# A change to a kernel

A Trainium2 kernel in Tile. Each change is traced through the code before it is run; then its result is given, and at the end why.

## The inputs

From the reference program:

~~~python
kernel_name = 'mk_decoder_postln_d2_seqx_r4_f333b7'
~~~

The reference program's inputs, by name, type and shape:

~~~text
x: float32 [4, 512, 512]
ctx_1024: float32 [4, 512, 256]
fside_BxSx2_0: float32 [4, 512, 2]
L0_attn_Wq: float32 [512, 512]
L0_attn_bq: float32 [512]
L0_attn_Wk: float32 [512, 512]
L0_attn_bk: float32 [512]
L0_attn_Wv: float32 [512, 512]
L0_attn_bv: float32 [512]
L0_attn_Wo: float32 [512, 512]
L0_attn_bo: float32 [512]
L0_xattn_Wq: float32 [128, 256]
L0_xattn_bq: float32 [128]
L0_xattn_Wk: float32 [128, 256]
L0_xattn_bk: float32 [128]
L0_ffn_down_w: float32 [512, 256]
L0_ffn_down_b: float32 [256]
L0_ffn_up_w: float32 [256, 512]
L0_ffn_up_b: float32 [512]
L0_ffn_router_w: float32 [512, 8]
L0_ffn_router_b: float32 [8]
L0_ffn_shared_w1: float32 [256, 256]
L0_ffn_shared_b1: float32 [256]
L0_ffn_shared_w2: float32 [256, 256]
L0_ffn_shared_b2: float32 [256]
L0_ffn_core_w: float32 [512, 512]
L0_ffn_core_b: float32 [512]
L0_ffn_e0_w1: float32 [256, 256]
L0_ffn_e0_b1: float32 [256]
L0_ffn_e0_w2: float32 [256, 256]
L0_ffn_e0_b2: float32 [256]
L0_ffn_e1_w1: float32 [256, 512]
L0_ffn_e1_b1: float32 [512]
L0_ffn_e1_w2: float32 [512, 256]
L0_ffn_e1_b2: float32 [256]
L0_ffn_e2_w1: float32 [256, 768]
L0_ffn_e2_b1: float32 [768]
L0_ffn_e2_w2: float32 [768, 256]
L0_ffn_e2_b2: float32 [256]
L0_ffn_e3_w1: float32 [256, 1024]
L0_ffn_e3_b1: float32 [1024]
L0_ffn_e3_w2: float32 [1024, 256]
L0_ffn_e3_b2: float32 [256]
L0_ffn_e4_w1: float32 [256, 256]
L0_ffn_e4_b1: float32 [256]
L0_ffn_e4_w2: float32 [256, 256]
L0_ffn_e4_b2: float32 [256]
L0_ffn_e5_w1: float32 [256, 512]
L0_ffn_e5_b1: float32 [512]
L0_ffn_e5_w2: float32 [512, 256]
L0_ffn_e5_b2: float32 [256]
L0_ffn_e6_w1: float32 [256, 768]
L0_ffn_e6_b1: float32 [768]
L0_ffn_e6_w2: float32 [768, 256]
L0_ffn_e6_b2: float32 [256]
L0_ffn_e7_w1: float32 [256, 1024]
L0_ffn_e7_b1: float32 [1024]
L0_ffn_e7_w2: float32 [1024, 256]
L0_ffn_e7_b2: float32 [256]
L1_attn_Wqkv: float32 [512, 3072]
L1_attn_Wo: float32 [2048, 512]
L1_xattn_Wq: float32 [512, 512]
L1_xattn_Wkv: float32 [256, 1024]
L1_xattn_Wout: float32 [512, 512]
L1_xattn_bout: float32 [512]
L1_ffn_w_gate: float32 [2048, 512]
L1_ffn_w_up: float32 [2048, 512]
L1_ffn_w_down: float32 [512, 2048]
~~~

## The kernel

This version passes the check below. Parts that the changes do not touch are left out, as marked.

~~~python
from contextlib import ExitStack
import numpy as np
import concourse.bass as bass
import concourse.tile as tile
from concourse import mybir
# ... lines 6 to 11 stand in the diff
PSUM = bass.MemoryType.PSUM
P = 128
B, S, F = 4, 512, 512
T = B * S
CTX = 256
L = 256
HID = [256, 512, 768, 1024, 256, 512, 768, 1024]
N_EXP = len(HID)
COST_LAMBDA = 1e-07
H1 = 16
D1 = 128
INNER = 2048
LN_EPS = 1e-05
Q_EPS = 1e-05
MASK_NEG = -2.3819763e38
ROUND = 12582912.0
TWO_PI_HI = 6.28125
TWO_PI_LO = float(np.float64(2 * np.pi) - 6.28125)
# ... lines 30 to 36 stand in the diff
R_BV, R_BO, R_CORE, R_UP, R_OUT = range(5)
def _constants():
    c = np.zeros((P, N_CONST), np.float32)
    r = np.arange(P)
    c[r, C_ID + r] = 1.0
    c[r ^ 1, C_PERM + r] = 1.0
    c[:, C_MASK:C_MASK + P] = np.where(r[None, :] > r[:, None], np.float32(MASK_NEG), np.float32(0.0))
    e = np.arange(N_EXP)
    c[:, C_LT:C_LT + 64] = (e[None, :] < e[:, None]).astype(np.float32).reshape(1, 64)
    c[:, C_COST:C_COST + 8] = np.float32(COST_LAMBDA) * np.array([2 * L * h for h in HID], np.float32)
    c[:, C_EVEN] = (r // 16) % 2 == 0
    c[:, C_ODD] = (r // 16) % 2 == 1
    c[:, C_ROW0] = r % 32 == 16
    c[:, C_ROW1] = r % 32 == 0
    c[:, C_SEL:C_SEL + P] = r[:, None] % 32 == r[None, :] % 16
    half = 4
    freqs = np.float32(10000.0) ** (-np.arange(half, dtype=np.float32) / np.float32(half))
    f = freqs[(r % 8) // 2]
    c[:, C_FC] = f
# ... lines 56 to 70 stand in the diff
    wp = ctx.enter_context(tc.tile_pool(name="weights", bufs=10))
    xp = ctx.enter_context(tc.tile_pool(name="resid", bufs=1))
    cp = ctx.enter_context(tc.tile_pool(name="const", bufs=1))
# ... lines 74 to 79 stand in the diff
        pools.clear()
        for name, (bufs, space) in space_of.items():
            kind = {"space": PSUM} if space else {}
            pools[name] = held.enter_context(tc.tile_pool(name=name, bufs=bufs, **kind))
    WIDE = {"pp": (1, False), "ps_s": (3, True), "ps_t": (2, True), "ps_m": (3, True)}
    ctx.callback(held.close)
    V, A, G, PE = nc.vector, nc.scalar, nc.gpsimd, nc.tensor
    def act(tag, free, bufs=1, dtype=F32):
        return ap.tile([P, *free], dtype, tag=tag, name=tag, bufs=bufs)
    def tmp(dtype=F32):
        return tp.tile([P, 512], dtype, tag="tmp", name="tmp")
    def small(n, tag, bufs=2):
        return sp.tile([P, n], F32, tag=tag, name=tag, bufs=bufs)
    def prob(tag, free, bufs, dtype=F32):
        return pools["pp"].tile([P, *free], dtype, tag=tag, name=tag, bufs=bufs)
    def pss():
        return pools["ps_s"].tile([P, 512], F32, tag="s", name="ps_s")
    def pst(dtype=F32):
        if "ps_t" not in pools:
            return psm(dtype)
        return pools["ps_t"].tile([P, 512], dtype, tag="t", name="ps_t")
    def psm(dtype=F32):
        return pools["ps_m"].tile([P, 512], dtype, tag="m", name="ps_m")
    def psb():
        return pools["ps_b"].tile([P, 2, 512], F32, tag="b", name="ps_b")
    def weight(free=(2048,), dtype=F32):
        return wp.tile([P, *free], dtype, tag="w", name="w")
    def load(src, free):
        w = weight(free)
        nc.sync.dma_start(w, src)
        return w
    def rows(w):
        return w.rearrange("(k p) n -> p k n", p=P)
    def tk(t):
        return slice(t * P, (t + 1) * P)
    def cols(b):
        return slice(b * S, (b + 1) * S)
    def mm(ps, lhs, rhs):
        n = len(lhs)
        for i, (x, y) in enumerate(zip(lhs, rhs)):
            PE.matmul(ps, lhsT=x, rhs=y, start=(i == 0), stop=(i == n - 1))
    kc = cp.tile([P, N_CONST], F32, tag="kc", name="kc")
    nc.sync.dma_start(kc, a["k_cols"])
    bc = cp.tile([P, N_COLS], F32, tag="bc", name="bc")
    nc.sync.dma_start(bc, a["b_cols"])
    pos_of = cp.tile([2 * B, P], F32, tag="pos_of", name="pos_of")
    nc.sync.dma_start(pos_of, a["k_pos"])
    ident = kc[:, C_ID:C_ID + P]
    perm = kc[:, C_PERM:C_PERM + P]
    causal_mask = kc[:, C_MASK:C_MASK + P]
    identb = cp.tile([P, P], BF16, tag="identb", name="identb")
    V.tensor_copy(identb, ident)
    ones = cp.tile([P, P], F32, tag="ones", name="ones")
    G.memset(ones, 1.0)
    def bias_row(i):
        t = ap.tile([P, 512], F32, tag="bias", name="bias", bufs=2)
        nc.sync.dma_start(t, a["b_rows"][i].partition_broadcast(P))
        return t
    def load_xt(b):
        xt = act("xT", [4, S])
        nc.sync.dma_start(xt, rows(a["xT"])[:, :, cols(b)])
        return xt
    xt0 = load_xt(0)
    w_q = load(rows(a["L0_attn_Wq"]), (4, F))
    w_k = load(rows(a["L0_attn_Wk"]), (4, F))
    w_v = load(rows(a["L0_attn_Wv"]), (4, F))
    bv = bias_row(R_BV)
    w_o = load(rows(a["L0_attn_Wo"]), (4, F))
    bo = bias_row(R_BO)
    X = []
    for t in range(T // P):
        x = xp.tile([P, F], F32, tag=f"x{t}", name=f"x{t}")
        nc.sync.dma_start(x, a["x"][tk(t), :])
        X.append(x)
    w_x0 = weight((2, 2, P))
    nc.sync.dma_start(w_x0[:, 0], rows(a["L0_xattn_WqT"]))
    nc.sync.dma_start(w_x0[:, 1], rows(a["L0_xattn_WkT"]))
    def layernorm(b):
        mv = small(8, "mv")
        for i in range(4):
            st = sp.tile([P, 6], F32, tag="bn", name="bn")
            V.bn_stats(st, X[4 * b + i])
            V.bn_aggr(mv[:, 2 * i:2 * i + 2], st)
        rstd = small(4, "rstd")
        A.activation(rstd, mv.rearrange("p (t s) -> p t s", s=2)[:, :, 1], AF.Sqrt, bias=LN_EPS)
        V.reciprocal(rstd, rstd)
        for i in range(4):
            x = X[4 * b + i]
            V.tensor_scalar(x, x, mv[:, 2 * i:2 * i + 1], rstd[:, i:i + 1], ALU.subtract, ALU.mult)
    def transposed(b):
        xt = act("xT", [4, S])
        for k in range(4):
            pt = pst()
            for t in range(4):
                PE.transpose(pt[:, tk(t)], X[4 * b + t][:, tk(k)], ident)
            if k % 2:
                V.tensor_copy(xt[:, k, :], pt)
            else:
                A.copy(xt[:, k, :], pt)
        return xt
    def softmax_scores(q, k, causal=False):
        ps, sums, nmax = [], small(4, "sums", 3), small(4, "nmax", 3)
# ... lines 182 to 193 left out
    def softmax_transposed(scored, causal=False):
        ps, sums = scored
# ... lines 196 to 200 left out
        for c in range(4):
            lo = c if causal else 0
            pt = pst()
# ... lines 204 to 212 left out
    def pipelined(heads, first, second):
        held = None
        for h in heads:
            got = first(h)
            if held is not None:
                second(*held)
            held = (h, got)
        second(*held)
    def add_projection(b, lhs, rhs):
        for t in range(4):
            ps = psm()
            mm(ps, [x[:, tk(t)] for x in lhs], rhs)
            V.tensor_tensor(X[4 * b + t], X[4 * b + t], ps, ALU.add)
    def chunks(w):
        return [w[:, k, :] for k in range(w.shape[1])]
    def l0_attn(xt0):
        open_pools({"pp": (1, False), "ps_s": (4, True), "ps_t": (2, True), "ps_m": (2, True)})
        scale = 1.0 / float(np.sqrt(8.0))
        pairs = [(b, m) for b in range(B) for m in range(4)]
        st, qk, acc, soft, turned = {"xt": xt0}, {}, {}, {}, {}
# ... lines 233 to 271 left out
        def normalise(n, qi):
            probs, sums, _ = soft[n]
# ... lines 274 to 277 left out
        def turn(n, qi, i):
            if (n, i) not in turned:
                turned[n, i] = prob(f"PT{i}", [4, S], 1)
            p, pt = soft[n][0][qi, i], pst()
            for c in range(4):
                PE.transpose(pt[:, tk(c)], p[:, tk(c)], ident)
            dst = turned[n, i][:, :, tk(qi)]
            src = pt.rearrange("p (c q) -> p c q", c=4)
            if i:
                A.copy(dst, src)
            else:
                V.tensor_copy(dst, src)
        def values(n):
# ... lines 291 to 294 left out
            for c in range(4):
                for i in range(2):
                    h = 2 * m + i
                    PE.matmul(av[half(i), :], lhsT=st["v"][:, c, 64 * h:64 * h + 64],
                              rhs=turned[n, i][:, c, :], start=(c == 0), stop=(c == 3))
            A.copy(st["ft"][:, m, :], av)
            del turned[n, 0], turned[n, 1], soft[n]
        N = len(pairs)
        for n in range(2):
            for step in range(4):
                project(n, step)
# ... lines 306 to 311 left out
        for n, (b, m) in enumerate(pairs):
            for step in range(4):
                turn(n, step, 0)
                if n + 1 < N:
                    scores(n + 1, step)
                turn(n, step, 1)
                if n + 2 < N:
                    project(n + 2, step)
                if n + 1 < N and step:
                    normalise(n + 1, step - 1)
            if m == 1 and b + 1 < B:
                st["xt"] = load_xt(b + 1)
            values(n)
            if n + 1 < N:
                normalise(n + 1, 3)
            if m == 3:
                if b + 1 < B:
                    prep_values(b + 1)
                add_projection(b, chunks(st["ft"]), chunks(w_o))
                layernorm(b)
    l0_attn(xt0)
    open_pools(WIDE)
    def load_ctx(b):
        c = prob("ctx", [2, S], 1)
        nc.sync.dma_start(c, rows(a["ctxT"])[:, :, cols(b)])
        return c
    def l0_xattn(b):
        c = load_ctx(b)
        q, k = prob("q", [S], 3), prob("k", [S], 3)
        ps = psm()
        mm(ps, chunks(w_x0[:, 0]), chunks(c))
        V.tensor_scalar(q, ps, bc[:, B_XQ:B_XQ + 1], None, ALU.add)
        ps = psm()
        mm(ps, chunks(w_x0[:, 1]), chunks(c))
        A.activation(k, ps, AF.Identity, bias=bc[:, B_XK:B_XK + 1])
        scored = softmax_scores(q, k)
        xt = transposed(b)
# ... lines 349 to 362 left out
        pos = ap.tile([2 * B, S], F32, tag="bias", name="pos", bufs=2)
        for b in range(B):
            nc.sync.dma_start(pos[2 * b:2 * b + 2, :], a["posT"][:, cols(b)])
        ps = psm()
        PE.matmul(ps, lhsT=pos_of, rhs=pos, start=True, stop=True)
        sine(turns[0], ps, kc[:, C_FC:C_FC + 1], float(np.pi / 2))
        sine(turns[1], ps, kc[:, C_FS:C_FS + 1], 0.0)
    def load_ffn0():
        core = load(rows(a["L0_ffn_core_w"]), (4, F))
# ... lines 372 to 374 left out
        nc.sync.dma_start(down, rows(a["L0_ffn_down_w"]))
        nc.sync.dma_start(up, rows(a["L0_ffn_up_w"]))
        rw = cp.tile([P, 4, N_EXP], F32, tag="rw", name="rw")
        nc.sync.dma_start(rw, rows(a["L0_ffn_router_w"]))
        rb = cp.tile([P, N_EXP], F32, tag="rb", name="rb")
        nc.sync.dma_start(rb, a["L0_ffn_router_b"].partition_broadcast(P))
        return core, down, up, rw, rb
    def load_expert(e):
        name = f"L0_ffn_e{e}" if e < N_EXP else "L0_ffn_shared"
        hid = HID[e] if e < N_EXP else L
        n1, n2 = 2 * hid, hid // P * L
        if n1 + n2 <= 2048:
            w = weight()
            w1, w2 = w[:, :n1], w[:, n1:n1 + n2]
        else:
            w1, w2 = weight()[:, :n1], weight()[:, :n2]
        w1 = w1.rearrange("p (k n) -> p k n", k=2)
        w2 = w2.rearrange("p (k n) -> p k n", n=L)
        nc.sync.dma_start(w1, rows(a[name + "_w1"]))
        nc.sync.dma_start(w2, rows(a[name + "_w2"]))
        return w1, w2
    core_w, down_w, up_w, rw, rb = load_ffn0()
    order = [N_EXP, *range(N_EXP)]
# ... lines 398 to 552 stand in the diff
            V.scalar_tensor_tensor(y[0:64], ps[64:128], scale, sin[64:128], ALU.mult, ALU.mult)
            V.scalar_tensor_tensor(y[64:128], ps[0:64], scale, sin[0:64], ALU.mult, ALU.mult)
            G.tensor_tensor(dst, x, y, ALU.add)
        heads = [(b, h) for b in range(B) for h in range(H1)]
        st, qs, ks, ps_q, ps_sm = {}, {}, {}, {}, {}
        def prep_values(b):
            v = prob("v", [4, F], 1)
            for t in range(4):
                ps = psm()
                mm(ps, [st["xt"][:, k, tk(t)] for k in range(4)], chunks(wv))
                A.copy(v[:, t, :], ps)
            st["v"] = v
        def keys(n):
            b, h = heads[n]
            if h % 4 == 0:
                ps = psm()
                mm(ps, [wk[:, k, tk(h // 4)] for k in range(4)], chunks(st["xt"]))
                ks[b, h // 4] = prob("k", [S], 3)
                rope(ks[b, h // 4], ps, 1.0)
# ... lines 572 to 593 left out
        def normalise(n, qi):
            probs, sums, _ = ps_sm[n]
# ... lines 596 to 598 left out
        def turn(n, c):
            probs = ps_sm[n][0]
            pt = pst()
            for qi in range(c, 4):
                PE.transpose(pt[:, tk(qi)], probs[qi][:, tk(c)], ident)
            sb = prob("PT", [S], 6)
            if c % 2:
                V.tensor_copy(sb[:, c * P:], pt[:, c * P:])
            else:
                A.copy(sb[:, c * P:], pt[:, c * P:])
            return sb
# ... lines 610 to 633 left out
        for n, (b, h) in enumerate(heads):
# ... lines 635 to 637 left out
            for i in range(4):
                qi = 3 - i
                if n + 1 < N:
                    scores(n + 1, qi)
                if n + 2 < N:
                    queries(n + 2, i)
                pts.append(turn(n, i))
                if n + 1 < N and i:
                    normalise(n + 1, qi + 1)
            values(n, pts)
            if n + 1 < N:
# ... lines 649 to 654 stand in the diff
                layernorm(b)
                if b + 1 < B:
                    prep_values(b + 1)
    quant = {}
    EARLY, MIDDLE, LATE = range(3)
    def quantized(plan, name, n, sums_at, rounds_at):
        src = rows(a[name])
        per = 2048 // n
        got = {}
        def chunk(c):
            got["w"] = load(src[:, per * c:per * (c + 1), :], (per, n))
        def half(w, i):
            return w.rearrange("p k n -> p (k n)")[:, 1024 * i:1024 * i + 1024]
        def add_up(c, i):
            if c == 0 and i == 0:
                got["part"] = small(8, "part", 1)
            V.tensor_reduce(got["part"][:, 2 * c + i:2 * c + i + 1], half(got["w"], i), AX.X, ALU.add,
                            apply_absolute_value=True)
        def scale_of():
            row = small(1, "one", 8)
            V.tensor_reduce(row, got["part"], AX.X, ALU.add)
            ps = pst()
            PE.matmul(ps[:, :1], lhsT=ones, rhs=row, start=True, stop=True)
            scale = cp.tile([P, 1], F32, tag=f"ws_{name}", name="ws")
            V.tensor_scalar(scale, ps[:, :1], 1.0 / (F * INNER), Q_EPS, ALU.mult, ALU.add)
            got["inv"] = cp.tile([P, 1], F32, tag=f"wi_{name}", name="wi")
            V.reciprocal(got["inv"], scale)
            wq = got["wq"] = [weight((2 * per, n), BF16) for _ in range(2)]
# ... lines 683 to 695 left out
    def l1_xattn():
        even, odd = kc[:, C_EVEN:C_EVEN + 1], kc[:, C_ODD:C_ODD + 1]
        mask = (even, odd)
        one_row = (kc[:, C_ROW0:C_ROW0 + 1], kc[:, C_ROW1:C_ROW1 + 1])
        st, qk, pts, avs, kept, vv, maxes = {}, {}, {}, {}, {}, [], []
        def strip(i):
            return slice(32 * i, 32 * i + 32)
        def load_batch(b):
            own = weight((4, S))
# ... lines 705 to 713 left out
        def turn_residual(b, k):
            if k == 0:
                st["xt"] = act("xT", [4, S])
            pt = psm()
# ... lines 718 to 739 left out
        def rotate(what):
            cos, sin = st["rope"]
# ... lines 742 to 758 left out
        def row_maxes(g, qi, half, s):
            at = maxes[g % 2][:, qi, :].rearrange("p (i c) -> p i c", c=32)
            V.tensor_reduce(at[:, 2 * half:2 * half + 2, 16 * (1 - g % 2)], s, AX.X, ALU.max, negate=True)
        def turn_maxes(g):
            pt, q = psm(), qk["q", g]
# ... lines 764 to 792 left out
        def invert_sums():
            pt = psm()
# ... lines 795 to 797 left out
            of = pt.rearrange("p (q i u c) -> p q i u c", q=4, u=2, c=16)
# ... lines 799 to 855 left out
        for name, n, steps in (("L1_ffn_gateT", INNER, (2, 19)), ("L1_ffn_upT", INNER, (35, 52)),
                               ("L1_ffn_downT", F, (68, 110))):
            quantized(plan, name, n, *steps)
        def begin(i):
# ... lines 860 to 874 left out
        def run():
# ... lines 876 to 883 left out
            N = 32 * B
            for step in range(min(x for x, _ in todo), max(x for x, _ in todo) + 1):
                ahead, now, past = step + 5, step, step - 1
                for half in range(2):
                    if 0 <= ahead < N:
                        s1 = psb()
                        first_pass(ahead // 4, ahead % 4, half, s1)
                    if 0 <= now < N:
                        s2 = psb()
                        second_pass(now // 4, now % 4, 1 - half, s2)
                    if 0 <= ahead < N:
                        row_maxes(ahead // 4, ahead % 4, half, s1)
                    if 0 <= now < N:
                        exponentials(now // 4, now % 4, 1 - half, s2)
                    if half == 0:
                        for f, args in todo.get((step, EARLY), ()):
                            f(*args)
                        if 0 <= past < N:
                            values(past // 4, past % 4)
                        for f, args in todo.get((step, MIDDLE), ()):
                            f(*args)
                for f, args in todo.get((step, LATE), ()):
# ... lines 906 to 912 stand in the diff
        wg, sg = quant["L1_ffn_gateT"]
        wu, su = quant["L1_ffn_upT"]
        wd, sd = quant["L1_ffn_downT"]
        def quantize(x, scratch, xq, s):
            V.tensor_reduce(s, x, AX.X, ALU.max, apply_absolute_value=True)
            V.tensor_scalar(s, s, 1.0 / 127.0, Q_EPS, ALU.mult, ALU.add)
            inv = small(1, "one", 8)
            V.reciprocal(inv, s)
            V.tensor_scalar(scratch, x, inv, ROUND, ALU.mult, ALU.add)
            A.activation(xq, scratch, AF.Copy, bias=-ROUND)
        def flipped(dst, src, n):
            for c in range(n // 4):
                pt = pst(BF16)
                for i in range(4):
                    PE.transpose(pt[:, tk(i)], src[:, tk(4 * c + i)], identb)
                V.tensor_copy(dst[:, 4 * c:4 * c + 4, :], pt.rearrange("p (k n) -> p k n", k=4))
        def first(t):
            s = small(1, "one", 8)
            xq, xqt = tmp(BF16), prob("q", [4, P], 3, BF16)
            quantize(X[t], tmp(), xq, s)
            flipped(xqt, xq, 4)
            gs, us = small(1, "one", 8), small(1, "one", 8)
            V.tensor_tensor(gs, s, sg, ALU.mult)
            V.tensor_tensor(us, s, su, ALU.mult)
            h = [prob("P", [512], 8) for _ in range(4)]
            for n in range(4):
                pg, pu = pss(), psm()
                nn = slice(512 * n, 512 * n + 512)
                mm(pg, chunks(xqt), [w[:, nn] for w in wg])
                mm(pu, chunks(xqt), [w[:, nn] for w in wu])
                g = tmp()
                A.activation(g, pg, AF.Silu, scale=gs)
                V.scalar_tensor_tensor(h[n], pu, us, g, ALU.mult, ALU.mult)
            return h
        def second(t, h):
            part, s, inv = small(4, "part4"), small(1, "one", 8), small(1, "one", 8)
            for n in range(4):
                V.tensor_reduce(part[:, n:n + 1], h[n], AX.X, ALU.max, apply_absolute_value=True)
            V.tensor_reduce(s, part, AX.X, ALU.max)
            V.tensor_scalar(s, s, 1.0 / 127.0, Q_EPS, ALU.mult, ALU.add)
            V.reciprocal(inv, s)
            hq = prob("v", [4, 512], 1, BF16)
            for n in range(4):
                V.tensor_scalar(h[n], h[n], inv, ROUND, ALU.mult, ALU.add)
                A.activation(hq[:, n, :], h[n], AF.Copy, bias=-ROUND)
            hqt = act("attnT", [16, P], dtype=BF16)
            flipped(hqt, hq.rearrange("p n c -> p (n c)"), 16)
            po = psm()
            mm(po, chunks(hqt), wd)
            ds = small(1, "one", 8)
            V.tensor_tensor(ds, s, sd, ALU.mult)
            V.scalar_tensor_tensor(X[t], po, ds, X[t], ALU.mult, ALU.add)
            if t % 4 == 3:
                layernorm(t // 4)
                for i in range(4):
                    nc.sync.dma_start(out[tk(t - 3 + i), :], X[t - 3 + i])
        pipelined(range(T // P), first, second)
    l1_ffn()
def _layout(inp):
    f = {k: np.asarray(v) for k, v in inp.items()}
    d = {"x": f["x"].reshape(T, F)}
    d["xT"] = d["x"].T
    d["ctxT"] = f["ctx_1024"].reshape(T, CTX).T
    d["posT"] = f["fside_BxSx2_0"].reshape(T, 2).T
    for n in ("Wq", "Wk", "Wv", "Wo"):
        d[f"L0_attn_{n}"] = f[f"L0_attn_{n}"]
    d["L0_xattn_WqT"], d["L0_xattn_WkT"] = f["L0_xattn_Wq"].T, f["L0_xattn_Wk"].T
    for n in ("down_w", "up_w", "router_w", "router_b", "shared_w1", "shared_w2", "core_w"):
        d[f"L0_ffn_{n}"] = f[f"L0_ffn_{n}"]
    for e in range(N_EXP):
        for n in ("w1", "w2"):
            d[f"L0_ffn_e{e}_{n}"] = f[f"L0_ffn_e{e}_{n}"]
    for n in ("L1_attn_Wqkv", "L1_attn_Wo", "L1_xattn_Wq", "L1_xattn_Wkv", "L1_xattn_Wout"):
        d[n] = f[n]
    for n in ("gate", "up", "down"):
        d[f"L1_ffn_{n}T"] = f[f"L1_ffn_w_{n}"].T
    along = [f["L0_attn_bq"], f["L0_attn_bk"], f["L0_xattn_bq"], f["L0_xattn_bk"], f["L0_ffn_down_b"]]
    along += [f[f"L0_ffn_e{e}_b1"] for e in range(N_EXP)] + [f["L0_ffn_shared_b1"]]
# ... lines 991 to 996 stand in the diff
def build(arrays):
    import concourse.bacc as bacc
    nc = bacc.Bacc("TRN2", target_bir_lowering=False, num_devices=1)
    args = {k: nc.dram_tensor(f"in_{k}", v.shape, mybir.dt.from_np(v.dtype), kind="ExternalInput").ap()
            for k, v in arrays.items()}
    out = nc.dram_tensor("out_0", (T, F), F32, kind="ExternalOutput").ap()
    with tile.TileContext(nc) as tc:
        decoder_kernel(tc, args, out)
    return nc
def kernel(**inputs):
# ... lines 1007 to 1010 left out
    return r.results[0]["out_0"].reshape(B, S, F)
~~~

## The check

Each version is built for the chip and then run in the instruction-level simulator with its race detector on. The run must end, and the outputs must be finite and agree with the reference within bounds. A version can fail by a data race, a semaphore race, a deadlock, NaN or inf, wrong values, a read of memory that it has not written, or a refusal by the build. The simulator fills memory that was never written with NaN and refuses most reads of bytes that still belong to an earlier tile. Tile gives a tile its slot at its first write; tiles of one tag take their slots in the order in which the code first writes them, while other ready work may be reordered; a deadlock over slots is found when the kernel is built. The race detector takes semaphore waits and drains, with what follows from them, as order. Queue order serves between TensorE's matmuls and transposes, except in the row-tile case below; on another engine it does not order a compute instruction's write after an earlier compute instruction's read, whatever the distance. It also counts as data races, when nothing orders them, two engines on one PSUM bank and 32-partition quadrant, reads included; two matmuls from different row tiles of one tiling mode into one bank and quadrant; and two Pool instructions in which different Q7 cores both read or both write the same 16 partitions, the cores being counted from each operand's start partition. A wait on an engine's compute instruction covers its earlier compute instructions. Most reads of SBUF or PSUM bytes last written under another tensor's name are refused, padding included.

## Change 1, to the kernel above

~~~diff
--- before.py
+++ after.py
@@ -6,6 +6,7 @@
 from concourse._compat import with_exitstack
 F32 = mybir.dt.float32
 BF16 = mybir.dt.bfloat16
+I32 = mybir.dt.int32
 AF = mybir.ActivationFunctionType
 ALU = mybir.AluOpType
 AX = mybir.AxisListType
@@ -30,7 +31,9 @@
 PI_IN = 3.1415925
 C_ID, C_PERM, C_MASK, C_LT, C_COST, C_EVEN, C_ODD, C_FC, C_FS, C_B2W, C_ROW0, C_ROW1, C_SEL = (
     0, 128, 256, 384, 448, 456, 457, 458, 459, 460, 461, 462, 463)
-N_CONST = 591
+C_BELOW, C_BASE = 591, 719
+N_CONST = 727
+ROOM, BLOCK, MORE = T, 512, 384
 B_Q, B_K, B_XQ, B_XK, B_DOWN, B_E1 = 0, 4, 8, 9, 10, 12
 N_HCH = sum(HID) // P
 N_COLS = B_E1 + N_HCH + L // P
@@ -56,15 +59,15 @@
     c[:, C_FS] = np.where(r % 2 == 0, -f, f)
     c[:N_EXP, C_B2W] = 1.0
     c[N_EXP, C_B2W] = 0.1
-    sel8 = np.zeros((N_EXP, N_EXP, P), np.float32)
-    sel8[e, e, :] = 1.0
+    c[:, C_BELOW:C_BELOW + P] = r[:, None] < r[None, :]
+    c[:, C_BASE:C_BASE + N_EXP] = e * ROOM
     pos_of = np.zeros((2 * B, P), np.float32)
     pos_of[2 * (r // 32) + (r % 16) // 8, r] = 1.0
     fr = np.float32(1.0) / np.float32(10000.0) ** (np.arange(0, D1, 2, dtype=np.float32) / np.float32(D1))
     ang = np.arange(S, dtype=np.float32)[None, :] * fr[:, None]
     cos, sin = np.cos(ang), np.sin(ang)
     rope = np.stack([np.concatenate([cos, cos]), np.concatenate([sin, -sin])]).astype(np.float32)
-    return {"k_cols": c, "k_sel8": sel8.reshape(N_EXP, N_EXP * P), "k_pos": pos_of, "k_rope": rope}
+    return {"k_cols": c, "k_pos": pos_of, "k_rope": rope}
 @with_exitstack
 def decoder_kernel(ctx: ExitStack, tc: tile.TileContext, a: dict, out: bass.AP):
     nc = tc.nc
@@ -74,6 +77,7 @@
     ap = ctx.enter_context(tc.tile_pool(name="act", bufs=1))
     tp = ctx.enter_context(tc.tile_pool(name="tmp", bufs=4))
     sp = ctx.enter_context(tc.tile_pool(name="small", bufs=2))
+    dp = ctx.enter_context(tc.tile_pool(name="lists", bufs=1, space=bass.MemoryType.DRAM))
     pools, held = {}, ExitStack()
     def open_pools(space_of):
         held.close()
@@ -398,155 +402,298 @@
     experts = {e: load_expert(e) for e in order[:2]}
     for b in range(B):
         l0_xattn(b)
-    def gates(b, xt, gt):
+    def l0_ffn():
+        hidden_of = dp.tile([N_EXP * ROOM, L], F32, tag="hidden", name="hidden")
+        result_of = dp.tile([N_EXP * ROOM, L], F32, tag="result", name="result")
+        slots = [cp.tile([P, T // P], I32, tag=f"slot{k}", name="slot") for k in range(2)]
+        share = [cp.tile([P, T // P], F32, tag=f"share{k}", name="share") for k in range(2)]
+        run = cp.tile([P, N_EXP], F32, tag="run", name="run")
+        counts = cp.tile([P, 12], I32, tag="counts", name="counts")
+        cub, ub = bias_row(R_CORE), bias_row(R_UP)
+        b_down = prob("ctx", [2, S], 1).rearrange("p k n -> p (k n)")[:, :L]
+        nc.sync.dma_start(b_down, a["b_down"].partition_broadcast(P))
+        G.tensor_tensor(cub, cub, ub, ALU.add)
+        G.memset(run, 0.0)
+        b1g = cp.tile([P, N_HCH], F32, tag="b1g", name="b1g")
+        A.activation(b1g, bc[:, B_E1:B_E1 + N_HCH], AF.Gelu)
+        gh, shared = [weight(), weight()], [weight(), weight()]
+        base = {e: B_E1 + sum(HID[:e]) // P for e in range(N_EXP + 1)}
+        st, rt, scatters, now = {}, {}, [], {}
         def t48(m):
             return sp.tile([P, 4, N_EXP], F32, tag=f"t48_{m}", name="t48", bufs=1)
         def along(x):
             return x.unsqueeze(2).to_broadcast([P, 4, N_EXP])
-        ps = psm()
-        lg = t48(0)
-        for t in range(4):
-            mm(ps[:, 8 * t:8 * t + 8], [xt[:, k, tk(t)] for k in range(4)], chunks(rw))
-        V.tensor_tensor(lg, ps[:, :32].rearrange("p (t e) -> p t e", t=4),
-                        rb.unsqueeze(1).to_broadcast([P, 4, N_EXP]), ALU.add)
-        V.tensor_tensor(lg, lg, kc[:, C_COST:C_COST + 8].unsqueeze(1).to_broadcast([P, 4, N_EXP]),
-                        ALU.subtract)
-        mx, sm = small(4, "mx", 1), small(4, "sm", 1)
-        V.tensor_reduce(mx, lg, AX.X, ALU.max)
-        V.tensor_tensor(lg, lg, along(mx), ALU.subtract)
-        A.activation(lg, lg, AF.Exp)
-        V.tensor_reduce(sm, lg, AX.X, ALU.add)
-        V.reciprocal(sm, sm)
-        p = t48(1)
-        V.tensor_tensor(p, lg, along(sm), ALU.mult)
-        above, ties = (tmp()[:, :256].rearrange("p (t e j) -> p t e j", t=4, e=8) for _ in range(2))
-        pj = p.unsqueeze(2).to_broadcast([P, 4, 8, 8])
-        pe = p.unsqueeze(3).to_broadcast([P, 4, 8, 8])
-        lower = kc[:, C_LT:C_LT + 64].rearrange("p (e j) -> p e j", e=8)
-        V.tensor_tensor(ties, pj, pe, ALU.is_equal)
-        V.tensor_tensor(ties, ties, lower.unsqueeze(1).to_broadcast([P, 4, 8, 8]), ALU.mult)
-        V.tensor_tensor(above, pj, pe, ALU.is_gt)
-        V.tensor_tensor(above, above, ties, ALU.add)
-        rank, first, second = t48(2), t48(3), t48(4)
-        V.tensor_reduce(rank, above, AX.X, ALU.add)
-        V.tensor_scalar(first, rank, 0.0, None, ALU.is_equal)
-        V.tensor_scalar(second, rank, 1.0, None, ALU.is_equal)
-        p1, p2 = small(4, "p1", 1), small(4, "p2", 1)
-        V.tensor_tensor(lg, first, p, ALU.mult)
-        V.tensor_reduce(p1, lg, AX.X, ALU.add)
-        V.tensor_tensor(lg, second, p, ALU.mult)
-        V.tensor_reduce(p2, lg, AX.X, ALU.add)
-        e2, g1 = small(4, "e2", 1), small(4, "g1", 1)
-        V.tensor_tensor(e2, p2, p1, ALU.subtract)
-        A.activation(e2, e2, AF.Exp)
-        V.tensor_scalar(g1, e2, 1.0, None, ALU.add)
-        V.reciprocal(g1, g1)
-        V.tensor_tensor(e2, e2, g1, ALU.mult)
-        V.tensor_tensor(first, first, along(g1), ALU.mult)
-        V.tensor_tensor(second, second, along(e2), ALU.mult)
-        V.tensor_tensor(first, first, second, ALU.add)
-        pt = pst()
-        for t in range(4):
-            PE.transpose(pt[:N_EXP, tk(t)], first[:, t, :], ident)
-        V.tensor_copy(gt[:, cols(b)], pt[:N_EXP, :])
-    def l0_ffn():
-        cub, ub = bias_row(R_CORE), bias_row(R_UP)
-        G.tensor_tensor(cub, cub, ub, ALU.add)
-        b1g = cp.tile([P, N_HCH], F32, tag="b1g", name="b1g")
-        A.activation(b1g, bc[:, B_E1:B_E1 + N_HCH], AF.Gelu)
-        gh = [weight(), weight()]
-        acc = [weight(), weight()]
-        gt = pools["pp"].tile([N_EXP, T], F32, tag="v", name="gt", bufs=1)
-        for b in range(B):
-            xt = transposed(b)
+        def rows_of(i):
+            return gh[i // 8][:, L * (i % 8):L * (i % 8) + L]
+        def hidden(b):
+            xt = st["xt"] = transposed(b)
+            for t in (0, 2):
+                ps = psm()
+                for u in range(2):
+                    mm(ps[:, L * u:L * u + L], [xt[:, k, tk(t + u)] for k in range(4)], chunks(down_w))
+                i = 4 * b + t
+                g = gh[i // 8][:, L * (i % 8):L * (i % 8) + 2 * L]
+                V.tensor_tensor(g.rearrange("p (u n) -> p u n", u=2), ps.rearrange("p (u n) -> p u n", u=2),
+                                b_down.unsqueeze(1).to_broadcast([P, 2, L]), ALU.add)
+                A.activation(g, g, AF.Gelu)
+            gx = st["gx", b] = prob("v", [4, S], 1) if b == 2 else act("attnT", [4, S])
+            A.activation(gx, xt, AF.Gelu)
+        def logits(b):
+            ps, lg, xt = psm(), t48(0), st["xt"]
+            for t in range(4):
+                mm(ps[:, 8 * t:8 * t + 8], [xt[:, k, tk(t)] for k in range(4)], chunks(rw))
+            V.tensor_tensor(lg, ps[:, :32].rearrange("p (t e) -> p t e", t=4),
+                            rb.unsqueeze(1).to_broadcast([P, 4, N_EXP]), ALU.add)
+            V.tensor_tensor(lg, lg, kc[:, C_COST:C_COST + 8].unsqueeze(1).to_broadcast([P, 4, N_EXP]),
+                            ALU.subtract)
+            mx, sm = small(4, "mx", 1), small(4, "sm", 1)
+            V.tensor_reduce(mx, lg, AX.X, ALU.max)
+            V.tensor_tensor(lg, lg, along(mx), ALU.subtract)
+            A.activation(lg, lg, AF.Exp)
+            V.tensor_reduce(sm, lg, AX.X, ALU.add)
+            V.reciprocal(sm, sm)
+            p = t48(1)
+            V.tensor_tensor(p, lg, along(sm), ALU.mult)
+            above, ties = (tmp()[:, :256].rearrange("p (t e j) -> p t e j", t=4, e=8) for _ in range(2))
+            pj = p.unsqueeze(2).to_broadcast([P, 4, 8, 8])
+            pe = p.unsqueeze(3).to_broadcast([P, 4, 8, 8])
+            lower = kc[:, C_LT:C_LT + 64].rearrange("p (e j) -> p e j", e=8)
+            V.tensor_tensor(ties, pj, pe, ALU.is_equal)
+            V.tensor_tensor(ties, ties, lower.unsqueeze(1).to_broadcast([P, 4, 8, 8]), ALU.mult)
+            V.tensor_tensor(above, pj, pe, ALU.is_gt)
+            V.tensor_tensor(above, above, ties, ALU.add)
+            rank, first, second = t48(2), t48(3), t48(4)
+            V.tensor_reduce(rank, above, AX.X, ALU.add)
+            V.tensor_scalar(first, rank, 0.0, None, ALU.is_equal)
+            V.tensor_scalar(second, rank, 1.0, None, ALU.is_equal)
+            both, before = t48(5), t48(6)
+            V.tensor_tensor(both, first, second, ALU.add)
+            V.tensor_copy(before[:, 0, :], run)
+            for t in range(3):
+                V.tensor_tensor(before[:, t + 1, :], before[:, t, :], both[:, t, :], ALU.add)
+            V.tensor_tensor(run, before[:, 3, :], both[:, 3, :], ALU.add)
+            rt[b] = first, second, both, before
+            p1, p2 = small(4, "p1", 1), small(4, "p2", 1)
+            V.tensor_tensor(lg, first, p, ALU.mult)
+            V.tensor_reduce(p1, lg, AX.X, ALU.add)
+            V.tensor_tensor(lg, second, p, ALU.mult)
+            V.tensor_reduce(p2, lg, AX.X, ALU.add)
+            g1, e2 = (x[:, 4 * b:4 * b + 4] for x in share)
+            V.tensor_tensor(e2, p2, p1, ALU.subtract)
+            A.activation(e2, e2, AF.Exp)
+            V.tensor_scalar(g1, e2, 1.0, None, ALU.add)
+            V.reciprocal(g1, g1)
+            V.tensor_tensor(e2, e2, g1, ALU.mult)
+        def send(b):
+            first, second, both, before = rt.pop(b)
+            ps, place = pst(), t48(0)
+            flat = [x.rearrange("p t e -> p (t e)") for x in (both, before)]
+            mm(ps[:, :32], [kc[:, C_BELOW:C_BELOW + P], ones], flat)
+            V.tensor_tensor(place, ps[:, :32].rearrange("p (t e) -> p t e", t=4),
+                            kc[:, C_BASE:C_BASE + 8].unsqueeze(1).to_broadcast([P, 4, N_EXP]), ALU.add)
+            for mask, slot in zip((first, second), slots):
+                at = small(4, "at")
+                V.tensor_tensor(mask, mask, place, ALU.mult)
+                V.tensor_reduce(at, mask, AX.X, ALU.add)
+                V.tensor_copy(slot[:, 4 * b:4 * b + 4], at)
+            for i in range(4 * b, 4 * b + 4):
+                for slot in slots:
+                    s = G.indirect_dma_start(out=hidden_of[:], out_offset=bass.IndirectOffsetOnAxis(
+                        ap=slot[:, i:i + 1], axis=0), in_=rows_of(i), in_offset=None).ins
+                    for other in scatters:
+                        tc.declare_no_dep(s, other, reason="every token has rows of its own")
+                    scatters.append(s)
+            if b == B - 1:
+                ps = pst()
+                PE.matmul(ps[:, :N_EXP], lhsT=ones, rhs=run, start=True, stop=True)
+                each = counts.rearrange("p (n c) -> p n c", c=3)
+                pairs = ps[:, :N_EXP].rearrange("p (n c) -> p n c", c=2)
+                most = small(4, "most", 1)
+                V.tensor_reduce(most, pairs, AX.X, ALU.max)
+                V.tensor_copy(each[:, :, 0], most)
+                V.tensor_copy(each[:, :, 1:3], pairs)
+        def core(b):
+            add_projection(b, chunks(st.pop(("gx", b))), chunks(core_w))
+        def products(e, n, x, col, sink):
+            w1, w2 = experts[e]
+            nj = w2.shape[1]
+            def first(j):
+                c = base[e] + j
+                ps = psm()
+                mm(ps[:, :n], [w1[:, k, tk(j)] for k in range(2)], x)
+                h, hg = prob("q", [S], 3), prob("k", [S], 3)
+                A.activation(h[:, :n], ps[:, :n], AF.Gelu, bias=bc[:, c:c + 1])
+                if e < N_EXP:
+                    V.tensor_scalar(hg[:, :n], h[:, :n], b1g[:, c - B_E1:c - B_E1 + 1], None, ALU.subtract)
+                else:
+                    V.tensor_scalar(hg, h, 0.1, None, ALU.mult)
+                return hg
+            def second(j, hg):
+                if j == 0:
+                    now["o"] = [pss(), pss()]
+                if e < N_EXP:
+                    for t in range(n // P):
+                        PE.matmul(now["o"][t // 2][:, L * (t % 2):L * (t % 2) + L], lhsT=hg[:, tk(t)],
+                                  rhs=w2[:, j, :], start=(j == 0), stop=(j == nj - 1))
+                else:
+                    for m in range(2):
+                        PE.matmul(now["o"][m], lhsT=w2[:, j, tk(m)], rhs=hg, start=(j == 0), stop=(j == nj - 1))
+                if j == nj - 1:
+                    sink(now["o"])
+            return [(lambda j=j: first(j), lambda hg, j=j: second(j, hg)) for j in range(nj)]
+        def run_pieces(pieces, between=()):
+            held, between = None, dict(between)
+            for i, (first, second) in enumerate(pieces):
+                got = first()
+                if i in between:
+                    between[i]()
+                if held:
+                    held[0](held[1])
+                held = second, got
+            held[0](held[1])
+        def shared_expert(b):
+            x = [prob("PT", [S], 6) for _ in range(2)]
             for m in range(2):
-                ps = psm()
-                mm(ps, [down_w[:, k, tk(m)] for k in range(4)], chunks(xt))
-                A.activation(gh[m][:, cols(b)], ps, AF.Gelu, bias=bc[:, B_DOWN + m:B_DOWN + m + 1])
-            gates(b, xt, gt)
-            gx = act("attnT", [4, S])
-            A.activation(gx, xt, AF.Gelu)
-            for t in range(4):
-                G.tensor_tensor(X[4 * b + t], X[4 * b + t], cub, ALU.add)
-            add_projection(b, chunks(gx), chunks(core_w))
-        sel8 = ap.tile([N_EXP, N_EXP, P], F32, tag="attnT", name="sel8")
-        nc.sync.dma_start(sel8, a["k_sel8"].rearrange("k (e p) -> k e p", e=N_EXP))
+                pt = pst()
+                for t in range(4):
+                    PE.transpose(pt[:, tk(t)], rows_of(4 * b + t)[:, tk(m)], ident)
+                V.tensor_copy(x[m], pt)
+            def sink(o):
+                A.copy(shared[0][:, cols(b)], o[0])
+                V.tensor_copy(shared[1][:, cols(b)], o[1])
+            run_pieces(products(N_EXP, S, x, None, sink))
+        def fetch(e, start, n, got=None):
+            got = got if got is not None else prob("ctx", [n // P, L], 1)
+            at = e * ROOM + start
+            d = nc.sync.dma_start(got, hidden_of[at:at + n, :].rearrange("(u p) n -> p u n", p=P)).ins
+            for s in scatters:
+                tc.add_manual_dep(d, s.name, mybir.DependencyInfo(
+                    mybir.DependencyClass.Sync, mybir.DependencyReason.DATA), reason="rows of the list")
+            return got
+        def turn(got, n):
+            x = [prob("PT", [S], 6) for _ in range(2)]
+            for m in range(2):
+                pt = pst()
+                for t in range(n // P):
+                    PE.transpose(pt[:, tk(t)], got[:, t, tk(m)], ident)
+                if m:
+                    V.tensor_copy(x[m][:, :n], pt[:, :n])
+                else:
+                    A.copy(x[m][:, :n], pt[:, :n])
+            return x
+        def store(e, start, n):
+            def sink(o):
+                for i in range((n // P + 1) // 2):
+                    u = min(2, n // P - 2 * i)
+                    r, w = prob("P", [S], 8), L * u
+                    if i:
+                        V.tensor_copy(r[:, :w], o[i][:, :w])
+                    else:
+                        A.copy(r[:, :w], o[i][:, :w])
+                    at = e * ROOM + start + 2 * i * P
+                    nc.sync.dma_start(result_of[at:at + u * P, :].rearrange("(u p) n -> p u n", p=P),
+                                      r[:, :w].rearrange("p (u n) -> p u n", u=u))
+            return sink
+        def block(e, start, n, x, between=()):
+            run_pieces(products(e, n, [y[:, :n] for y in x], None, store(e, start, n)), between)
+        def add_every(e):
+            w2 = experts[e][1]
+            ps, at = pst(), base[e] - B_E1
+            mm(ps[:1, :L], [b1g[:, at + i:at + i + 1] for i in range(w2.shape[1])], chunks(w2))
+            V.tensor_tensor(every, every, ps[:1, :L], ALU.add)
+        hidden(0)
+        logits(0)
+        core(0)
+        hidden(1)
+        send(0)
+        logits(1)
+        shared_expert(0)
+        hidden(2)
+        send(1)
+        logits(2)
+        core(1)
+        shared_expert(1)
+        hidden(3)
+        send(2)
+        logits(3)
         b2 = ap.tile([N_EXP + 1, L], F32, tag="bias", name="b2", bufs=2)
         nc.sync.dma_start(b2, a["b2_rows"])
-        every = pools["pp"].tile([1, L], F32, tag="every", name="every", bufs=1)
+        every = prob("cos", [S], 1)[:1, :L]
         ps = pst()
         PE.matmul(ps[:1, :L], lhsT=kc[:N_EXP + 1, C_B2W:C_B2W + 1], rhs=b2, start=True, stop=True)
         V.tensor_copy(every, ps[:1, :L])
-        steps = [(n, e, b, j) for n, e in enumerate(order) for b in range(B)
-                 for j in range((HID[e] if e < N_EXP else L) // P)]
-        base = {e: B_E1 + sum(HID[:e]) // P for e in range(N_EXP + 1)}
-        now = {}
-        def first(step):
-            n, e, b, j = step
-            if b == 0 and j == 0 and n + 1 < len(order) and order[n + 1] not in experts:
-                experts[order[n + 1]] = load_expert(order[n + 1])
-            w1, w2 = experts[e]
-            nj = w2.shape[1]
-            if e < N_EXP and b == 0 and j == 0:
-                ps = pst()
-                mm(ps[:1, :L], [b1g[:, base[e] - B_E1 + i:base[e] - B_E1 + i + 1] for i in range(nj)],
-                   chunks(w2))
-                V.tensor_tensor(every, every, ps[:1, :L], ALU.add)
-            if e < N_EXP and j == 0:
-                ps = pst()
-                PE.matmul(ps, lhsT=sel8[:, e, :], rhs=gt[:, cols(b)], start=True, stop=True)
-                now["g"] = tmp()
-                A.copy(now["g"], ps)
-            ps = psm()
-            mm(ps, [w1[:, k, tk(j)] for k in range(2)], [g[:, cols(b)] for g in gh])
-            h = prob("q", [S], 3)
-            c = base[e] + j
-            A.activation(h, ps, AF.Gelu, bias=bc[:, c:c + 1])
-            hg = prob("k", [S], 3)
-            if e < N_EXP:
-                V.scalar_tensor_tensor(hg, h, b1g[:, c - B_E1:c - B_E1 + 1], now["g"],
-                                       ALU.subtract, ALU.mult)
-            else:
-                V.tensor_scalar(hg, h, 0.1, None, ALU.mult)
-            return hg
-        def second(step, hg):
-            n, e, b, j = step
-            _, w2 = experts[e]
-            nj = w2.shape[1]
-            if j == 0:
-                now["o"] = [pss(), pss()]
-            for m in range(2):
-                PE.matmul(now["o"][m], lhsT=w2[:, j, tk(m)], rhs=hg, start=(j == 0), stop=(j == nj - 1))
-            if j == nj - 1:
-                for m in range(2):
-                    o = acc[m][:, cols(b)]
-                    if n == 0:
-                        V.tensor_copy(o, now["o"][m])
-                    else:
-                        V.tensor_tensor(o, o, now["o"][m], ALU.add)
+        shared_expert(2)
+        send(3)
         all_angles()
-        pipelined(steps, first, second)
+        experts.update((e, load_expert(e)) for e in range(1, 4))
+        shared_expert(3)
+        add_every(0)
+        add_every(1)
+        def add_bias():
+            for x in X:
+                G.tensor_tensor(x, x, cub, ALU.add)
+        turned = {0: turn(fetch(0, 0, BLOCK), BLOCK)}
+        add_bias()
+        for e in range(N_EXP):
+            ahead = {}
+            if e + 1 < N_EXP:
+                got = fetch(e + 1, 0, BLOCK)
+                ahead[1] = lambda: turned.update({e + 1: turn(got, BLOCK)})
+            block(e, 0, BLOCK, turned.pop(e), ahead)
+            if 0 < e < N_EXP - 1:
+                add_every(e + 1)
+            if e % 2 == 0:
+                continue
+            got = act("xT", [2, MORE // P, L])
+            more = [fetch(e - 1 + i, BLOCK, MORE, got[:, i]) for i in range(2)]
+            most, *count = nc.values_load_multi_w_load_instructions(counts[0:1, 3 * (e // 2):3 * (e // 2) + 3])[1]
+            with tc.If(most > BLOCK):
+                for i in range(2):
+                    with tc.If(count[i] > BLOCK):
+                        block(e - 1 + i, BLOCK, MORE, turn(more[i], MORE))
+            experts.update((i, load_expert(i)) for i in range(e + 3, min(e + 5, N_EXP)))
         everyT = cp.tile([P, 2], F32, tag="everyT", name="everyT")
         for m in range(2):
             ps = pst()
             PE.matmul(ps[:, :1], lhsT=every[:, tk(m)], rhs=ones[:1, :1], start=True, stop=True)
             V.tensor_copy(everyT[:, m:m + 1], ps[:, :1])
+        results = {}
         for b in range(B):
-            o = act("xT", [2, S])
+            y = results[b] = weight((4, 2, L))
+            for t in range(4):
+                for k in range(2):
+                    G.indirect_dma_start(out=y[:, t, k, :], out_offset=None, in_=result_of[:],
+                                         in_offset=bass.IndirectOffsetOnAxis(
+                                             ap=slots[k][:, 4 * b + t:4 * b + t + 1], axis=0))
+        core(2)
+        core(3)
+        def finish(b):
+            y, o = results.pop(b), prob("ctx", [2, S], 1)
+            for t in range(4):
+                g1, g2 = (x[:, 4 * b + t:4 * b + t + 1] for x in share)
+                A.activation(y[:, t, 0, :], y[:, t, 0, :], AF.Copy, scale=g1)
+                V.scalar_tensor_tensor(y[:, t, 0, :], y[:, t, 1, :], g2, y[:, t, 0, :], ALU.mult, ALU.add)
             for m in range(2):
-                V.tensor_scalar(o[:, m, :], acc[m][:, cols(b)], everyT[:, m:m + 1], None, ALU.add)
+                pt = pst()
+                for t in range(4):
+                    PE.transpose(pt[:, tk(t)], y[:, t, 0, tk(m)], ident)
+                V.scalar_tensor_tensor(o[:, m, :], pt, everyT[:, m:m + 1], shared[m][:, cols(b)],
+                                       ALU.add, ALU.add)
             add_projection(b, chunks(o), chunks(up_w))
             layernorm(b)
-    l0_ffn()
-    def l1_attn(at_end):
+        return finish
+    finish = l0_ffn()
+    def l1_attn(at_start, at_end):
+        cos, sin = prob("cos", [S], 1), prob("sin", [S], 1)
+        nc.sync.dma_start(cos, a["k_rope"][0])
+        nc.sync.dma_start(sin, a["k_rope"][1])
         wqkv = rows(a["L1_attn_Wqkv"])
         wk = load(wqkv[:, :, 4 * F:5 * F], (4, F))
         wv = load(wqkv[:, :, 5 * F:6 * F], (4, F))
-        wq = [load(wqkv[:, :, g * F:(g + 1) * F], (4, F)) for g in range(4)]
-        wo = [load(rows(a["L1_attn_Wo"])[:, 4 * g:4 * g + 4, :], (4, F)) for g in range(4)]
-        cos, sin = prob("cos", [S], 1), prob("sin", [S], 1)
-        nc.sync.dma_start(cos, a["k_rope"][0])
-        nc.sync.dma_start(sin, a["k_rope"][1])
+        wq, wo = [None] * 4, [None] * 4
+        for of, g in ((wq, 0), (wq, 1), (wo, 0), (wq, 2), (wo, 1), (wq, 3), (wo, 2), (wo, 3)):
+            src = wqkv[:, :, g * F:(g + 1) * F] if of is wq else rows(a["L1_attn_Wo"])[:, 4 * g:4 * g + 4, :]
+            of[g] = load(src, (4, F))
         def rope(dst, ps, scale):
             x, y = tmp(), tmp()
             V.scalar_tensor_tensor(x, ps, scale, cos, ALU.mult, ALU.mult)
@@ -649,6 +796,8 @@
                 normalise(n + 1, 0)
             if h == 13 and b + 1 < B:
                 st["xt"] = transposed(b + 1)
+            if n < 3:
+                at_start(n)
             if n >= N - 5:
                 at_end(n - N + 5)
             if h == 15:
@@ -906,7 +1055,8 @@
                     f(*args)
         return begin, run
     begin, run = l1_xattn()
-    l1_attn(begin)
+    finish(0)
+    l1_attn(lambda n: finish(n + 1), begin)
     run()
     open_pools(WIDE)
     def l1_ffn():
@@ -991,6 +1141,7 @@
     d["b_cols"] = np.concatenate(along).reshape(N_COLS, P).T
     d["b_rows"] = np.stack([f[n] for n in ("L0_attn_bv", "L0_attn_bo", "L0_ffn_core_b", "L0_ffn_up_b",
                                            "L1_xattn_bout")])
+    d["b_down"] = f["L0_ffn_down_b"]
     d["b2_rows"] = np.stack([f[f"L0_ffn_e{e}_b2"] for e in range(N_EXP)] + [f["L0_ffn_shared_b2"]])
     d.update(_constants())
     return {k: np.ascontiguousarray(v) for k, v in d.items()}
~~~

### Trace

1. The hunks, in order.
- `I32` is added; `N_CONST` goes from 591 to 727 with `C_BELOW`, `C_BASE`; `ROOM, BLOCK, MORE = T, 512, 384`.
- `_constants`: `sel8` leaves; a strict triangle and `e * ROOM` enter.
- A DRAM pool `lists` is opened.
- `l0_ffn` becomes routed: DRAM tiles `hidden`, `result`; tiles `slot0/1`, `share0/1`, `run`, `counts`; tags `ctx`, `v`, `attnT`, `PT`, `P`, `cos`, `xT`, `w`; PSUM tags `s`, `t`, `m`; indirect DMAs; nested `tc.If`; it returns `finish`.
- `l1_attn` gains `at_start`; `cos`, `sin` move up; `wq`, `wo` loads are interleaved.
- `at_start(n)` for `n < 3`; `finish(0)` runs before `l1_attn`.
- `_layout` gains `b_down`.

2. Constants. `C_SEL` = 463, plus 128 gives 591 = `C_BELOW`; plus 128 gives 719 = `C_BASE`; plus 8 gives 727. The ranges abut without overlap.

3. `hidden(b)`. `ps` is `psm()`, [128, 512] fp32, one bank. `mm(ps[:, L*u:L*u+L], ...)` runs all four k for u = 0, then all four for u = 1. Does the second `start=True` harm the first group? It clears bits only, and the first group has finished, so its data stays. With i = 4b+t: b = 0 writes `gh[0]` columns 0..1023, b = 1 columns 1024..2047, b = 3 `gh[1]` 1024..2047. `rows_of(i)` matches. The add has one PSUM input.

4. Slots in `send`. `before[:, t]` holds the per-partition count of earlier tiles; `ones` sums it over partitions, and `C_BELOW` (`r[:, None] < r[None, :]`) adds earlier partitions of the same tile. The place is therefore unique per expert, below 2048 = `ROOM`; with `e * ROOM` the largest is 16383, exact in fp32 and inside the 16384 rows. `place = t48(0)` reuses the slot of `lg`, whose last reader in `logits(b)` precedes it. `logits(b+1)` comes after `send(b)`, so tags `t48_3..6` are free.

5. The scatters. The Trainium skill, "DMA: Bandwidth & Descriptors", requires unique destination indices inside one scatter; step 4 gives that. `declare_no_dep` removes order between scatters only, and their rows are disjoint. `fetch` adds a Sync edge from each of the 32 scatters, all issued by `send(3)` before the first `fetch`.

6. What `fetch` reads. `fetch(0, 0, BLOCK)` reads `hidden_of[0:512, :]`. Who wrote those rows? Only the scatters, and only rows 0..count₀-1. There are 2048 × 2 = 4096 assignments and 8 × 512 = 4096 first-block rows, so all first blocks are full only when every count is exactly 512. The `MORE` fetches, rows 512..895 of each expert, stand outside `tc.If`. Together 8 × 896 = 7168 rows are read and 4096 are written. No line clears `hidden_of`. Unwritten DRAM is read on every input; it arrives as NaN by the simulator's fill, unless the read itself is refused as a read of unwritten memory. The NaN would travel through `PE.transpose` and `mm(ps[:, :n], ..., x)` into `Gelu`, staying in the columns of absent tokens, then into rows of `result_of` that no slot names. Whether it is flagged on the way depends on the simulator's finiteness check, which is not printed. This arises at the first expert whose count is under 512, or at the latest at `more` for e = 1.

7. `second(j, hg)` for e < 8, n = 512. At j = 0, `now["o"] = [pss(), pss()]`, two banks. The loop writes:
- t = 0: `o[0][:, 0:256]`; t = 1: `o[0][:, 256:512]`;
- t = 2: `o[1][:, 0:256]`; t = 3: `o[1][:, 256:512]`.
Every one carries `start=(j == 0)`. Are two groups open in one bank? Yes: t = 0 and t = 1 share a bank and all four quadrants, and both continue at j = 1.

8. The bits, by the Trainium skill, "PSUM — Partial Sum Buffer": a `first_mm` matmul clears the written-bits of its whole 2 KiB bank on the quadrants it writes, and a later matmul without it overwrites where the bit is clear. Matmuls complete in program order. For expert 0, nj = 256/128 = 2:
- j = 0, t = 0: clears the bank, writes 0..255, sets those bits.
- j = 0, t = 1: clears the bank again, so 0..255 lose their bits; sets 256..511.
- j = 1, t = 0: bits clear, so it overwrites; the j = 0 product is lost.
- j = 1, t = 1: accumulates.
For expert 3, nj = 8: t = 0 and t = 2 sum j = 1..7 only. In the `MORE` block, n = 384: t = 0 is spoiled by t = 1, while t = 2 is alone in `o[1]` and is right. Rows 0..127 and 256..383 of an expert are real tokens where its count reaches them, so about half of the routed results lose one hidden chunk, half of the sum for experts 0 and 4. By the rule for the bits, the overwrite holds on every schedule and every input.

9. The shared branch writes `now["o"][m]` whole, one group per bank, as the removed code did; it sums correctly. `logits` and `add_every` finish each group before the next starts.

10. Tag `w`, 10 slots. Before the expert loop: core, down, up (their allocation lines are left out), shared expert 1, expert 0 1, `gh` 2, `shared` 2, at most 9. `down` ends with `hidden(3)`; `gh` and the shared expert weights end with `shared_expert(3)`. Experts 1, 2, 3 take 1 (1024+1024 = 2048), 2 and 2. Live then: core, up, `shared` 2, experts 0..3 six, exactly 10; the last loads wait for `shared_expert(3)`, which needs no further `w` tile. After e = 1, experts 4, 5 take the two freed slots; after e = 3, experts 6, 7 take four. Then `results` need 4 beside core, up, `shared` 2, which makes 8. In `l1_attn`, `finish(1..3)` at n = 0..2 free the rest; what heads 0..2 need of `wq`, `wo` lies in lines left out.

11. Single-slot tags. `attnT`: `gx` of b = 0 is freed by `core(0)`, b = 1 by `core(1)` before `hidden(3)`; b = 2 uses `v`. `ctx`: `b_down` ends at `hidden(3)`, before `fetch(0)`. `cos`: `every` ends at `everyT`, before the rope load. `bias`: `ub` ends at the Pool add, leaving room for `b2`, then `pos`. `xT`: `got` follows `logits(3)`. No cycle shows.

12. Coverage. An expert with more than 896 tokens would leave `result_of` rows unwritten for the gather; the counts depend on inputs not printed. `counts` is laid out as (max, c₀, c₁) per pair, matching `3 * (e // 2)`.

13. Weighing. The build may pass; nested `tc.If` and the `values_load` call cannot be judged from the printed lines. The unwritten rows of step 6 are met first in time, but they stay out of the outputs and stop the run only if the simulator refuses the DRAM read or flags the NaN in flight. The fault of step 8 is certain and, by the page's rule for the bits, leaves finite, wrong sums on the chip. The forecast is wrong values, with an earlier NaN or unwritten-read stop as the runner-up.

Verdict before the run: it gives wrong values (chance of passing: 3 in 100).

### Result

The version produced NaN or inf.

~~~text
NonfiniteError: hidden_3073 has 12288 nan elements, 9.375%
~~~

## Trying a fix

Step 6: 12288 elements at 9.375% make a 131072-element read of `hidden`, one `fetch` of 512 rows by 256; 48 rows were never scattered. The fetched rows need finite contents before the scatters. Step 8's bank clear, hidden behind this, is mended too.

~~~diff
--- before.py
+++ after.py
@@ -418,4 +418,11 @@
         A.activation(b1g, bc[:, B_E1:B_E1 + N_HCH], AF.Gelu)
         gh, shared = [weight(), weight()], [weight(), weight()]
+        G.memset(shared[0], 0.0)
+        clears = []
+        for e in range(N_EXP):
+            at, n = e * ROOM, BLOCK + MORE
+            clears.append(nc.sync.dma_start(
+                hidden_of[at:at + n, :].rearrange("(u p) n -> p u n", p=P),
+                shared[0][:, :n // P * L].rearrange("p (u n) -> p u n", n=L)).ins)
         base = {e: B_E1 + sum(HID[:e]) // P for e in range(N_EXP + 1)}
         st, rt, scatters, now = {}, {}, [], {}
@@ -501,4 +508,7 @@
                     s = G.indirect_dma_start(out=hidden_of[:], out_offset=bass.IndirectOffsetOnAxis(
                         ap=slot[:, i:i + 1], axis=0), in_=rows_of(i), in_offset=None).ins
+                    for clear in clears:
+                        tc.add_manual_dep(s, clear.name, mybir.DependencyInfo(
+                            mybir.DependencyClass.Sync, mybir.DependencyReason.DATA), reason="rows are cleared first")
                     for other in scatters:
                         tc.declare_no_dep(s, other, reason="every token has rows of its own")
@@ -535,5 +545,5 @@
                     for t in range(n // P):
                         PE.matmul(now["o"][t // 2][:, L * (t % 2):L * (t % 2) + L], lhsT=hg[:, tk(t)],
-                                  rhs=w2[:, j, :], start=(j == 0), stop=(j == nj - 1))
+                                  rhs=w2[:, j, :], start=(j == 0 and t % 2 == 0), stop=(j == nj - 1))
                 else:
                     for m in range(2):
~~~

Each expert's rows 0 to 895 are zeroed, and every scatter waits for all eight clears, so both `fetch` sizes read finite rows. The zeros come from `shared[0]`, whose later copies wait for the clears, so no slot is added. One `start` per bank keeps both halves' sums. Remaining risks are the extra manual edges, an expert above 896 tokens, and a gather check that would look at all of `result_of`. Chance of passing: 66 in 100.

The patched version stopped with an error in the simulator.

~~~text
RuntimeError: I-4007: start=False matmul into ps_s_4000 outside an open accumulation group in that PSUM bank (none started, already stopped, or the data belongs to another group): missing start=True?
~~~

### A second try, on top of the first

The NaN stop is gone: `fetch` was passed, so its cause was right. The half of the patch for step 8 fell short. The message names `ps_s_4000` and a `start=False` matmul outside an open group. Two groups shared that bank: `t` = 1 never got a start of its own, and `t` = 0 also gave `stop` before `t` = 1 had finished. The message does not say which of the two tripped it; either follows from opening one group for both column halves. Restoring `start=(j == 0)` would, on the chip, bring the lost sums back. A repair needs one group per bank, started and stopped by itself. The shared branch already has that form, whole token columns per `m`. Using it for every expert turns the result, so `store` has to transpose it back to token rows.

~~~diff
--- before.py
+++ after.py
@@ -542,11 +542,7 @@
                 if j == 0:
                     now["o"] = [pss(), pss()]
-                if e < N_EXP:
-                    for t in range(n // P):
-                        PE.matmul(now["o"][t // 2][:, L * (t % 2):L * (t % 2) + L], lhsT=hg[:, tk(t)],
-                                  rhs=w2[:, j, :], start=(j == 0 and t % 2 == 0), stop=(j == nj - 1))
-                else:
-                    for m in range(2):
-                        PE.matmul(now["o"][m], lhsT=w2[:, j, tk(m)], rhs=hg, start=(j == 0), stop=(j == nj - 1))
+                for m in range(2):
+                    PE.matmul(now["o"][m][:, :n], lhsT=w2[:, j, tk(m)], rhs=hg[:, :n],
+                              start=(j == 0), stop=(j == nj - 1))
                 if j == nj - 1:
                     sink(now["o"])
@@ -594,11 +590,18 @@
         def store(e, start, n):
             def sink(o):
+                y = [prob("P", [S], 8) for _ in range(2)]
+                A.copy(y[0][:, :n], o[0][:, :n])
+                V.tensor_copy(y[1][:, :n], o[1][:, :n])
                 for i in range((n // P + 1) // 2):
                     u = min(2, n // P - 2 * i)
                     r, w = prob("P", [S], 8), L * u
+                    pt = pst()
+                    for v in range(u):
+                        for m in range(2):
+                            PE.transpose(pt[:, tk(2 * v + m)], y[m][:, tk(2 * i + v)], ident)
                     if i:
-                        V.tensor_copy(r[:, :w], o[i][:, :w])
+                        V.tensor_copy(r[:, :w], pt[:, :w])
                     else:
-                        A.copy(r[:, :w], o[i][:, :w])
+                        A.copy(r[:, :w], pt[:, :w])
                     at = e * ROOM + start + 2 * i * P
                     nc.sync.dma_start(result_of[at:at + u * P, :].rearrange("(u p) n -> p u n", p=P),
~~~

Each `ps_s` bank now holds one group over `n` columns, started at `j` = 0 and stopped at the last `j`, so no product is lost and no group is refused. A block takes four of the eight `P` slots and passes `t` tiles through two slots, each freed by its copy. Both `n` = 512 and 384 are covered. What stays open is the gather's view of `result_of`, values under the nested `tc.If`, and counts above 896. Chance of passing: 74 in 100.

The patched version passed the check.

The pass confirms the cleared rows and the expert products together; no hunk was tested alone, nor the patched version on a chip. It cures both faults. It gives up direct token-row products, adding transposes and copies, and `shared[0]` now waits for the clears. Run two does not prove "`fetch` was passed" for the short list. "either follows from opening one group" is false of the stop: that came from `stop=(j == nj - 1)`, which the first patch left on `t` = 0. An expert with more than 896 tokens is still not handled; the patch does not touch that limit.

## Why change 1 failed

The rule that decides is the check's: unwritten memory holds NaN, and the run stops at most reads of it, here at a `fetch`, before any output. Before the change there were no DRAM lists; `gt` and `gh` were written whole over all tokens.

The second fault has two rules. By the Trainium skill, "PSUM — Partial Sum Buffer", a starting matmul clears the written-bits of its bank on the quadrants it writes, so two groups open in the same bank and quadrant cannot both start. The simulator also refuses a `start=False` matmul outside an open group, and a `stop` closes one. By the same page, groups on disjoint columns of a bank keep their sums on trn2 when only the first matmul issued there starts. The first patch's products were therefore refused by the simulator, not lost by the rule for the bits, and "A repair needs one group per bank" is too strict. The old `now["o"][m]` held one group per bank. The lost sums themselves were never seen in a run.

On a chip the padding rows would hold stale HBM bytes that no slot names; whether a non-finite value would stay in its own column was not run.

The trace in hindsight. Step 6 found the cause: "Unwritten DRAM is read on every input". Step 13 ranked it second: "they stay out of the outputs and stop the run only if the simulator refuses the DRAM read or flags the NaN in flight". The check lists "a read of memory that it has not written" as a failure of its own. Step 6's own count, 7168 rows read against 4096 written, made this fault as certain as that of step 8. It is also met earlier: `fetch` reads mid-run.

Step 6's "staying in the columns of absent tokens" was not run. Its "at the latest at `more` for e = 1" does not follow: had experts 0 and 1 each received 896 tokens or more, those rows would be written, and the unwritten read would come at a later expert. Steps 7 and 8 recount correctly from the rule for the bits, but the wrong values they predict were not observed: the first run stopped earlier, and the patched version has one group per bank.

To carry over. When a change fills a DRAM list by data-dependent scatters and reads it back in fixed-size blocks, count rows read against rows written and look for a line that initialises the rest. A certain read of unwritten rows is met mid-run and ranks above a wrong sum that shows only at the final comparison.
